# Depthwise double-convolution kernel: statistics accumulator moved to the first convolution's PSUM banks, im2row gather merged to two transfers per window, and per-slot engine order rearranged

A Trainium2 kernel in raw Bass, reviewed for correctness before it was run.

## The reference

~~~python
import numpy as np
import jax
import jax.numpy as jnp
def _softmax(x, axis=-1):
    return jax.nn.softmax(x, axis=axis)
def _gelu(x):
    return jax.nn.gelu(x, approximate=True)
def _silu(x):
    return jax.nn.silu(x)
def _sigmoid(x):
    return jax.nn.sigmoid(x)
def _layernorm(x, axis=-1, eps=1e-5):
    m = jnp.mean(x, axis=axis, keepdims=True)
    v = jnp.var(x, axis=axis, keepdims=True)
    return (x - m) / jnp.sqrt(v + eps)
def _scatter_add(tgt, idx, src, axis=0):
    return tgt.at[idx].add(src)
def _segment_sum(src, seg, n):
    return jax.ops.segment_sum(src, seg, n)
kernel_name = 'mk_conv_preact_d2_conv_nchw384_5fe62c'
def setup_inputs(seed: int = 0):
    np.random.seed(seed)
    _w = jnp.asarray
    def _rec_inputs():
        import jax
        import jax.numpy as jnp
        _gk = jax.random.key(seed)
        x = -0.0001836 + 1 * jax.random.normal(jax.random.fold_in(_gk, 1), (8, 384, 128, 128), jnp.float32)
        return x
    x = _rec_inputs()
    def _L0_conv_setup():
        import jax, jax.numpy as jnp
        import numpy as np
        from jax import lax
        C = 384
        key = jax.random.key(seed)
        k1, k2 = jax.random.split(key)
        x = jax.random.normal(k1, (16, C, 128, 128), dtype=jnp.float32)
        k = jax.random.normal(k2, (C, 1, 3, 3), dtype=jnp.float32)
        return {'x': x, 'k': k}
    _L0_conv_all = _L0_conv_setup()
    _L0_conv_in = {k: v for k, v in _L0_conv_all.items() if k in ('k', )}
    del _L0_conv_all
    def _L1_conv_setup():
        import jax, jax.numpy as jnp
        import numpy as np
        STRIDE = 1
        PAD = 3
        def _dwconv(x, w, stride, pad):
            C = x.shape[1]
            return jax.lax.conv_general_dilated(x, w, window_strides=(stride, stride), padding=[(pad, pad), (pad, pad)], dimension_numbers=('NCHW', 'OIHW', 'NCHW'), feature_group_count=C)
        key = jax.random.key(seed)
        k1, k2 = jax.random.split(key)
        x = jax.random.normal(k1, (16, 384, 64, 64), dtype=jnp.float32)
        k_sz = 7
        fan_out = 1 * k_sz * k_sz
        std = np.sqrt(2.0 / fan_out).astype(np.float32)
        weight = jax.random.normal(k2, (384, 1, k_sz, k_sz), dtype=jnp.float32) * std
        return {'x': x, 'weight': weight}
    _L1_conv_all = _L1_conv_setup()
    _L1_conv_in = {k: v for k, v in _L1_conv_all.items() if k in ('weight', )}
    del _L1_conv_all
    return {
        "x": x,
        "L0_conv_k": _L0_conv_in["k"],
        "L1_conv_weight": _L1_conv_in["weight"],
    }
def reference(x, L0_conv_k, L1_conv_weight):
    import jax
    import jax.numpy as jnp
    def _L0_conv_ref(x, k):
        import jax, jax.numpy as jnp
        import numpy as np
        from jax import lax
        C = 384
        return lax.conv_general_dilated(x, k, window_strides=(1, 1), padding=((1, 1), (1, 1)), rhs_dilation=(1, 1), dimension_numbers=('NCHW', 'OIHW', 'NCHW'), feature_group_count=C)
    def _L1_conv_ref(x, weight):
        import jax, jax.numpy as jnp
        import numpy as np
        STRIDE = 1
        PAD = 3
        def _dwconv(x, w, stride, pad):
            C = x.shape[1]
            return jax.lax.conv_general_dilated(x, w, window_strides=(stride, stride), padding=[(pad, pad), (pad, pad)], dimension_numbers=('NCHW', 'OIHW', 'NCHW'), feature_group_count=C)
        w_sym = (weight + jnp.rot90(weight, k=1, axes=(2, 3)) + jnp.rot90(weight, k=2, axes=(2, 3)) + jnp.rot90(weight, k=3, axes=(2, 3))) * 0.25
        return _dwconv(x, w_sym, STRIDE, PAD)
    def _gn(v, G=32, eps=1e-5):
        B_, C_, H_, W_ = v.shape
        g = v.reshape(B_, G, C_ // G, H_, W_)
        m = jnp.mean(g, axis=(2, 3, 4), keepdims=True)
        s = jnp.var(g, axis=(2, 3, 4), keepdims=True)
        return ((g - m) / jnp.sqrt(s + eps)).reshape(v.shape)
    def _ln_c(v, eps=1e-6):
        m = jnp.mean(v, axis=1, keepdims=True)
        s = jnp.var(v, axis=1, keepdims=True)
        return (v - m) / jnp.sqrt(s + eps)
    def _ln_t(v, eps=1e-5):
        m = jnp.mean(v, axis=-1, keepdims=True)
        s = jnp.var(v, axis=-1, keepdims=True)
        return (v - m) / jnp.sqrt(s + eps)
    def _to_tokens(v):
        B_, C_, H_, W_ = v.shape
        return v.reshape(B_, C_, H_ * W_).transpose(0, 2, 1)
    def _from_tokens(t, like):
        B_, C_, H_, W_ = like.shape
        return t.transpose(0, 2, 1).reshape(B_, C_, H_, W_)
    x = x + _L0_conv_ref(_gn(x), L0_conv_k)
    x = x + _L1_conv_ref(_gn(x), L1_conv_weight)
    return x
_drawn_inputs = setup_inputs
def setup_inputs(seed=0):
    import zlib
    import numpy as np
    out = dict(_drawn_inputs(seed))
    spreads = {}
    factors = {}
    for name, (base, spread) in spreads.items():
        noise = np.random.default_rng([zlib.crc32(name.encode()), seed]).standard_normal(out[name].shape)
        drawn = base * np.exp(spread * noise) if base else spread * noise
        out[name] = jnp.asarray(drawn.astype(out[name].dtype))
    for name, factor in factors.items():
        out[name] = (out[name] * factor).astype(out[name].dtype)
    return out
~~~

## The kernel before

This version passed the check below.

~~~python
from contextlib import ExitStack
import concourse.bass as bass
from concourse import mybir
F32, F16, BF16 = mybir.dt.float32, mybir.dt.float16, mybir.dt.bfloat16
ALU = mybir.AluOpType
ACT = mybir.ActivationFunctionType
AXX = mybir.AxisListType.X
P = 128
W = 128
GC = 12
NI = 4
CC = 4
CPU_ = GC // CC
RING = 4
BODY = RING * CPU_
AHEAD = 6
CONV2 = 4
K1, K2 = 3, 7
P1 = W + 4
O1 = 2
P2 = W + 4
O2 = 4
L1 = NI * P1
L2 = NI * P2 + 4
BL = 32
NB = P // BL
WIN = 42
HALO = 5
EDGE = 36
TERMS = 3
KW = TERMS * WIN
LANDED = 16 * TERMS * NB
CUT = 4
ZS, WS = 64.0, 256.0
EPS = 1e-5
Q = 32
QW = Q + K1 - 1
V1P = Q + QW - 1
V1 = V1P * K1 * 2
B1 = P * K1 * 2
R1 = QW * K1 * 2
V2P = WIN + BL - 1
V2 = V2P * K2
B2 = BL * K2
def conv_program(nc, x, k1_in, k2_in, out):
    G = x.shape[1] // GC
    HALVES = x.shape[0] // NI
    UNITS = G * HALVES
    NCH = UNITS * CPU_
    GCH = HALVES * CPU_
    assert HALVES == 2 and NCH % BODY == 0 and NCH >= 3 * BODY
    v1_all = nc.dram_tensor("v1_all", (G, GC * V1), F16, kind="Internal").ap()
    v2_all = nc.dram_tensor("v2_all", (G, 2 * GC * V2), F16, kind="Internal").ap()
    rows1 = nc.dram_tensor("rows1", (G * GC, Q, R1), F16, kind="Internal").ap()
    rows2 = nc.dram_tensor("rows2", (G, 2 * GC, WIN, B2), F16, kind="Internal").ap()
    with ExitStack() as ctx:
        def sb(name, shape, dt):
            return ctx.enter_context(nc.sbuf_tensor(name, shape, dt))
        def sem(name):
            return ctx.enter_context(nc.semaphore(name))
        X = sb("X", [P, RING, GC, NI, W], F32)
        H1 = sb("H1", [P, 2, 2, CC, L1], F16)
        H2 = sb("H2", [P, 2, 2, CC, L2], F16)
        BT = sb("BT", [P, 2, NB, CC, L2], F16)
        Z = sb("Z", [P, NI, CC * W], F32)
        DUMP = sb("DUMP", [P, 2, CC * W], BF16)
        BAND1 = sb("BAND1", [P, GC, B1], F16)
        BAND2 = sb("BAND2", [P, 2, GC, B2], F16)
        BN = sb("BN", [P, CPU_, NI, 6], F32)
        MQ1 = sb("MQ1", [P, NI, 2], F32)
        SS = sb("SS", [P, CPU_, NI, 2], F32)
        ST = sb("ST", [P, 2, NI, 2], F32)
        TMP = sb("TMP", [P, 2, 6, NI], F32)
        RB = sb("RB", [P, 2, 2, 2, NI], F32)
        SC = sb("SC", [P, 2, G], F32)
        ONES1 = sb("ONES1", [P, P], F32)
        ONES2 = sb("ONES2", [P, P], F32)
        PS = ctx.enter_context(nc.psum_tensor("PS", [P, 8, 512], F32))
        PA, PB = PS[:, 0:4, :], PS[:, 4:8, :]
        PST = PS[:, 7, 0:CPU_ * 2 * NI]
        wk = X[0:G, RING - 1, :, :, :].rearrange("g b c d -> g (b c d)")
        v1_sb = wk[:, 0:GC * V1 // 2].bitcast(F16)
        at = [GC * V1 // 2]
        def work(n):
            at[0] += n
            assert at[0] <= GC * NI * W
            return wk[:, at[0] - n:at[0]]
        NW1, NW2 = GC * K1 * K1, GC * K2 * K2
        w1_sb, w1_t = work(NW1), work(NW1)
        w2_sb, rot_a, rot_b = work(NW2), work(NW2), work(NW2)
        w2_sum = work(NW2)
        mx = work(2)
        inv = work(2)
        diag = work(2 * G)
        onesg = work(P)
        bt2 = BT[0:G, :, :, :, :].rearrange("g a b c d -> g (a b c d)")
        v2_sb = bt2[:, 0:2 * GC * V2]
        taps_loaded = [sem("taps_loaded1"), sem("taps_loaded2")]
        zeroed = sem("zeroed")
        prep = [sem("prep1"), sem("prep2")]
        scales_summed = sem("scales_summed")
        vectors_stored = [sem("vectors_stored1"), sem("vectors_stored2")]
        blocks_zeroed = sem("blocks_zeroed")
        passed = sem("passed")
        x_loaded = [sem(f"x_loaded{r}") for r in range(BODY)]
        stored = [sem(f"stored{r}") for r in range(BODY)]
        gathered = [sem(f"gathered{q}") for q in range(2)]
        rows1_cut = [sem("rows1_cut_first"), sem("rows1_cut_rest")]
        rows2_cut = [sem("rows2_cut_first"), sem("rows2_cut_rest")]
        band1_loaded = [sem(f"band1_loaded{c}") for c in range(CPU_)]
        band2_loaded = [sem(f"band2_loaded{k}") for k in range(2)]
        bn_done = sem("bn_done")
        mq_ready = sem("mq_ready")
        fin = [sem("fin1"), sem("fin2")]
        summed = [sem("summed1"), sem("summed2")]
        root = [sem("root1"), sem("root2")]
        normed = [sem("normed1"), sem("normed2")]
        hi_done = [sem("hi_done1"), sem("hi_done2")]
        lo_done = [sem("lo_done1"), sem("lo_done2")]
        conv1_done, conv2_done = sem("conv1_done"), sem("conv2_done")
        y_done = sem("y_done")
        squared = sem("squared")
        out_done = sem("out_done")
        bank_free = sem("bank_free")
        PREP = (3 + 3 + 2 * K1 + 1, 3 * (K2 + 1) + 3 + 3 + 2 * K2 + 1)
        FIN = 10
        def ring(n):
            return (n // CPU_) % RING
        def xs(n, img):
            c = n % CPU_
            return X[:, ring(n), c * CC:(c + 1) * CC, img, :]
        def flat32(tile):
            dims = " ".join("abcdef"[:len(tile.shape) - 1])
            return tile.rearrange(f"p {dims} -> p ({dims})").bitcast(F32)
        def part(H, n, which, img, off, pitch):
            return H[:, n % 2, which, :, off + img * pitch:off + img * pitch + W]
        def banks2(n):
            return PA if n in (NCH - CONV2, NCH - CONV2 + 2) else PB
        def walk(eng, slot):
            for t in range(-5, BODY):
                slot(t, lambda n: n)
            with eng.Fori(1, NCH // BODY - 1) as i:
                for t in range(BODY):
                    slot(t + BODY, lambda n: n - BODY + i * BODY)
            for t in range(NCH - BODY, NCH + 6):
                slot(t, lambda n: n)
        def wait_apart(eng, semaphore, value):
            eng.wait_ge(semaphore, value)
            if not isinstance(value, int):
                eng.sem_inc(passed, 1)
        def real(n):
            return 0 <= n < NCH
        block = ctx.enter_context(nc.Block())
        @block.sync
        def _(sp):
            sp.dma_start(w1_sb, k1_in.rearrange("(g c) o i j -> g (c o i j)", c=GC)).then_inc(taps_loaded[0], 16)
            sp.dma_start(w2_sb, k2_in.rearrange("(g c) o i j -> g (c o i j)", c=GC)).then_inc(taps_loaded[1], 16)
            def cut1(g0, g1):
                sp.dma_start(rows1[g0 * GC:g1 * GC],
                             bass.AP(v1_all.tensor, g0 * GC * V1 + (Q - 1) * 2 * K1,
                                     [[V1, (g1 - g0) * GC], [-2 * K1, Q], [1, R1]])).then_inc(rows1_cut[g0 > 0], 16)
            def cut2(g0, g1):
                sp.dma_start(rows2[g0:g1].rearrange("g c r k -> (g c) r k"),
                             bass.AP(v2_all.tensor, g0 * 2 * GC * V2 + (WIN - 1) * K2,
                                     [[V2, (g1 - g0) * 2 * GC], [-K2, WIN], [1, B2]])).then_inc(rows2_cut[g0 > 0], 16)
            def window(b):
                top = b * BL - HALO
                lo_row, hi_row = (0, EDGE) if b == 0 else (P - EDGE, P) if b == NB - 1 else (top, top + WIN)
                return lo_row, hi_row, lo_row - top
            def gather(n, k):
                q, which = n % 2, (0, 1, 0)[k]
                for b in (0, 2, 1, 3):
                    lo_row, hi_row, r0 = window(b)
                    first = TERMS * r0 + k
                    sp.dma_start(BT[first:first + TERMS * (hi_row - lo_row - 1) + 1:TERMS, q, b, :, :],
                                 H2[lo_row:hi_row, q, which, :, :]).then_inc(gathered[q], 16)
            def load(n, at):
                c, half = n % CPU_, (n // CPU_) % HALVES
                ch0 = (at(n - n % GCH) // GCH) * GC + c * CC
                for img in range(NI):
                    src = x[half * NI + img, bass.ds(ch0, CC), :, :].rearrange("c h w -> h c w")
                    sp.dma_start(xs(n, img), src).then_inc(x_loaded[n % BODY], 16)
            def slot(t, at):
                n = t + 2
                if real(n) and n % GCH < CPU_:
                    c = n % CPU_
                    g = at(n - c) // GCH
                    if n >= GCH:
                        if n == GCH:
                            sp.wait_ge(rows1_cut[1], 16)
                        wait_apart(sp, conv1_done, at(n) - CPU_ + 1)
                    elif n == 0:
                        sp.wait_ge(rows1_cut[0], 16)
                        sp.wait_ge(zeroed, 8)
                    for q in range(P // Q):
                        m0, m1 = max(q * Q - 1, 0), min((q + 1) * Q + 1, P)
                        k0 = (m0 - (q * Q - 1)) * 2 * K1
                        sp.dma_start(BAND1[q * Q:(q + 1) * Q, c * CC:(c + 1) * CC, m0 * 2 * K1:m1 * 2 * K1],
                                     rows1[bass.ds(g * GC + c * CC, CC), :, k0:k0 + (m1 - m0) * 2 * K1]
                                     .rearrange("c r k -> r c k")).then_inc(band1_loaded[c], 16)
                n = t
                if real(n) and n % GCH == 0:
                    g = at(n) // GCH
                    half = (n // GCH) % 2
                    if n == 0:
                        sp.wait_ge(prep[1], PREP[1])
                        sp.dma_start(v2_all, v2_sb).then_inc(vectors_stored[1], 16)
                        sp.wait_ge(vectors_stored[1], 16)
                        cut2(0, CUT)
                        sp.wait_ge(rows2_cut[0], 16)
                    elif n >= 2 * GCH:
                        if n == 2 * GCH:
                            sp.wait_ge(rows2_cut[1], (G // CUT - 1) * 16)
                        wait_apart(sp, conv2_done, at(n) - GCH)
                    for k, which in enumerate((0, 0, 1)):
                        sp.dma_start(BAND2[k:KW:TERMS, half, :, :],
                                     rows2[bass.ds(g, 1), which * GC:(which + 1) * GC, :, :]
                                     .rearrange("g c r k -> r (g c) k")).then_inc(band2_loaded[half], 16)
                if 0 < t < G // CUT:
                    cut2(t * CUT, (t + 1) * CUT)
                n = t - 3
                if real(n):
                    if n < 2:
                        sp.wait_ge(blocks_zeroed, 1)
                    else:
                        wait_apart(sp, conv2_done, at(n) - 1)
                    wait_apart(sp, hi_done[1], NI * at(n) + NI)
                    gather(n, 0)
                    gather(n, 2)
                    wait_apart(sp, lo_done[1], NI * at(n) + NI)
                    gather(n, 1)
                n = t + AHEAD
                if real(n) and n >= AHEAD - 3:
                    if n // CPU_ == RING - 1:
                        sp.wait_ge(vectors_stored[0], 16)
                        sp.wait_ge(vectors_stored[1], 16)
                        sp.wait_ge(scales_summed, 2)
                    if n >= BODY:
                        wait_apart(sp, stored[n % BODY], (at(n - n % BODY) // BODY) * (16 * NI))
                    load(n, at)
            for n in range(AHEAD - 3):
                load(n, lambda m: m)
            sp.wait_ge(prep[0], PREP[0])
            sp.dma_start(v1_all, v1_sb).then_inc(vectors_stored[0], 16)
            sp.wait_ge(vectors_stored[0], 16)
            cut1(0, 1)
            cut1(1, G)
            walk(sp, slot)
            for place in range(BODY):
                sp.wait_ge(stored[place], NCH // BODY * 16 * NI)
        @block.vector
        def _(dve):
            v = nc.vector
            done = [0, 0]
            w1v = w1_t.rearrange("g (c i j) -> g c i j", c=GC, i=K1)
            sq = lambda a: a.rearrange("g (c i j) -> g c i j", c=GC, i=K2)
            v1v = v1_sb.rearrange("g (c p j s) -> g c p j s", c=GC, p=V1P, j=K1)
            v2v = v2_sb.rearrange("g (s c p j) -> g s c p j", s=2, c=GC, p=V2P)
            def step(layer, ins):
                done[layer] += 1
                ins.then_inc(prep[layer], 1)
            def settle(layer):
                dve.wait_ge(prep[layer], done[layer])
            def add_rotations():
                prev = w2_sb
                for turn in range(3):
                    rot = (rot_a, rot_b, rot_a)[turn]
                    for i in range(K2):
                        step(1, v.tensor_copy(sq(rot)[:, :, i, :], sq(prev)[:, :, :, K2 - 1 - i]))
                    settle(1)
                    step(1, v.tensor_tensor(w2_sum, w2_sb if turn == 0 else w2_sum, rot, ALU.add))
                    settle(1)
                    prev = rot
            def prepare(layer):
                w, t, wt = ((w1_sb, w1_t, w1_t), (w2_sum, rot_b, rot_b))[layer]
                m, r = mx[:, layer:layer + 1], inv[:, layer:layer + 1]
                step(layer, v.tensor_scalar(t, w, -1.0, None, ALU.mult))
                settle(layer)
                step(layer, v.tensor_tensor(t, t, w, ALU.max))
                settle(layer)
                step(layer, v.reduce_max(m, t, AXX))
                settle(layer)
                step(layer, v.tensor_scalar(m, m, 1e-30, None, ALU.max))
                settle(layer)
                step(layer, v.reciprocal(r, m))
                settle(layer)
                step(layer, v.tensor_scalar(wt, w, r, WS, ALU.mult, ALU.mult))
                d = diag[:, layer * G:(layer + 1) * G]
                dve.wait_ge(zeroed, 4)
                step(layer, v.tensor_scalar(d, d, m, None, ALU.mult))
                settle(layer)
                if layer == 0:
                    rows = [(v1v[:, :, Q + 1 - dy, :, 0], v1v[:, :, Q + 1 - dy, :, 1], w1v[:, :, dy, :])
                            for dy in range(K1)]
                else:
                    rows = [(v2v[:, 0, :, WIN - K1 - dy, :], v2v[:, 1, :, WIN - K1 - dy, :], sq(wt)[:, :, dy, :])
                            for dy in range(K2)]
                    dve.wait_ge(zeroed, 11)
                for hi, lo, taps in rows:
                    step(layer, v.tensor_copy(hi, taps))
                settle(layer)
                for hi, lo, taps in rows:
                    step(layer, v.tensor_tensor(lo, taps, hi, ALU.subtract))
                assert done[layer] == PREP[layer]
            def take_scales(layer):
                dve.wait_ge(scales_summed, layer + 1)
                step(layer, v.tensor_scalar(SC[:, layer, :], PS[:, 7, layer * G:(layer + 1) * G],
                                            (1.0, 0.25)[layer] / (ZS * WS), None, ALU.mult))
                settle(layer)
            dve.wait_ge(taps_loaded[0], 16)
            prepare(0)
            take_scales(0)
            def finish(layer, u0, u):
                f, tmp, rb = fin[layer], TMP[:, layer], RB[:, layer, u0 % 2]
                mean, msq = ST[:, layer, :, 0], ST[:, layer, :, 1]
                steps = [0]
                def nxt(ins, wait=True):
                    steps[0] += 1
                    ins.then_inc(f, 1)
                    if wait:
                        dve.wait_ge(f, u * FIN + steps[0])
                dve.wait_ge(summed[layer], u + 1)
                if layer == 0:
                    nxt(v.tensor_copy(ST[:, 0, :, :], PST[:, 0:2 * NI].rearrange("p (i s) -> p i s", s=2)))
                else:
                    nxt(v.tensor_reduce(ST[:, 1, :, :], PST.rearrange("p (c i s) -> p i s c", c=CPU_, s=2), AXX,
                                        ALU.add))
                nxt(v.tensor_tensor(tmp[:, 0], mean, mean, ALU.mult))
                nxt(v.tensor_tensor(tmp[:, 1], msq, tmp[:, 0], ALU.subtract))
                nxt(v.tensor_scalar(tmp[:, 2], tmp[:, 1], 0.0, EPS, ALU.max, ALU.add))
                dve.wait_ge(root[layer], u + 1)
                nxt(v.reciprocal(tmp[:, 4], tmp[:, 3]))
                nxt(v.tensor_tensor(tmp[:, 0], tmp[:, 2], tmp[:, 4], ALU.mult))
                nxt(v.tensor_tensor(tmp[:, 1], tmp[:, 0], tmp[:, 4], ALU.mult))
                nxt(v.tensor_scalar(tmp[:, 5], tmp[:, 1], -0.5, 1.5, ALU.mult, ALU.add))
                nxt(v.scalar_tensor_tensor(rb[:, 0], tmp[:, 4], ZS, tmp[:, 5], ALU.mult, ALU.mult))
                nxt(v.scalar_tensor_tensor(rb[:, 1], mean, -1.0, rb[:, 0], ALU.mult, ALU.mult))
                assert steps[0] == FIN
            def add_conv2(n, at):
                if real(n):
                    c = n % CPU_
                    g = at(n - n % GCH) // GCH
                    dve.wait_ge(conv2_done, at(n) + 1)
                    for first, last, signal in ((CC - 1, CC, bank_free), (0, CC - 1, out_done)):
                        y = X[:, ring(n), c * CC + first:c * CC + last, :, :].rearrange("p c i w -> p (c i w)")
                        v.scalar_tensor_tensor(y, banks2(n)[:, first:last].rearrange("p b w -> p (b w)"),
                                               SC[:, 1, bass.ds(g, 1)], y, ALU.mult, ALU.add).then_inc(signal, 1)
            def slot(t, at):
                if t <= NCH:
                    add_conv2(t - 5, at)
                n = t - 3
                if real(n) and n % CPU_ == 0:
                    finish(1, n // CPU_, at(n) // CPU_)
                if real(n):
                    for img in range(NI):
                        m = NI * at(n) + img
                        dve.wait_ge(normed[1], m + 1)
                        dve.wait_ge(hi_done[1], m + 1)
                        v.tensor_tensor(part(H2, n, 1, img, O2, P2),
                                        Z[:, img, :].rearrange("p (c w) -> p c w", c=CC),
                                        part(H2, n, 0, img, O2, P2), ALU.subtract).then_inc(lo_done[1], 1)
                n = t + 1
                if real(n) and n % CPU_ == 0:
                    finish(0, n // CPU_, at(n) // CPU_)
                if t == 1:
                    take_scales(1)
                n = t
                if real(n):
                    c = n % CPU_
                    g = at(n - n % GCH) // GCH
                    dve.wait_ge(conv1_done, at(n) + 1)
                    for img in range(NI):
                        v.scalar_tensor_tensor(xs(n, img), PA[:, :, img * W:(img + 1) * W],
                                               SC[:, 0, bass.ds(g, 1)], xs(n, img), ALU.mult, ALU.add,
                                               accum_out=SS[:, c, img, 0:1]).then_inc(y_done, 1)
                n = t + 4
                if real(n):
                    c = n % CPU_
                    dve.wait_ge(x_loaded[n % BODY], (at(n - n % BODY) // BODY + 1) * (16 * NI))
                    for img in range(NI):
                        v.bn_stats(BN[:, c, img, :], xs(n, img)).then_inc(bn_done, 1)
                    if c == CPU_ - 1:
                        wait_apart(dve, bn_done, NI * at(n) + NI)
                        u = at(n - c) // CPU_
                        for img in range(NI):
                            v.bn_aggr(MQ1[:, img, :], BN[:, :, img, :]).then_inc(mq_ready, 1)
                        dve.wait_ge(mq_ready, u * (NI + 2) + NI)
                        v.tensor_tensor(TMP[:, 0, 0], MQ1[:, :, 0], MQ1[:, :, 0], ALU.mult).then_inc(mq_ready, 1)
                        dve.wait_ge(mq_ready, u * (NI + 2) + NI + 1)
                        v.tensor_tensor(MQ1[:, :, 1], MQ1[:, :, 1], TMP[:, 0, 0], ALU.add).then_inc(mq_ready, 1)
                if t > NCH:
                    add_conv2(t - 5, at)
                if t == -1:
                    dve.wait_ge(taps_loaded[1], 16)
                    add_rotations()
                if t == 0:
                    prepare(1)
            walk(dve, slot)
        @block.scalar
        def _(act):
            def normalise(layer, n, at):
                m = NI * at(n)
                if layer == 0:
                    if n == 0:
                        act.wait_ge(zeroed, 9)
                    if n >= 2:
                        wait_apart(act, conv1_done, at(n) - 1)
                for img in range(NI):
                    if layer == 1 and real(n + 3):
                        act.wait_ge(lo_done[0], m + 3 * NI + img + 1)
                    elif layer == 1:
                        act.wait_ge(lo_done[1], m - NI + img + 1)
                    elif real(n - 4):
                        act.wait_ge(lo_done[1], m - 4 * NI + img + 1)
                    elif n > 0:
                        act.wait_ge(lo_done[0], m - NI + img + 1)
                    rb = RB[:, layer, (n // CPU_) % 2]
                    if layer == 0:
                        nc.scalar.activation(part(H1, n, 0, img, O1, P1), xs(n, img), ACT.Identity,
                                             bias=rb[:, 1, img:img + 1],
                                             scale=rb[:, 0, img:img + 1]).then_inc(hi_done[0], 1)
                    nc.scalar.activation(Z[:, img, :].rearrange("p (c w) -> p c w", c=CC), xs(n, img),
                                         ACT.Identity, bias=rb[:, 1, img:img + 1],
                                         scale=rb[:, 0, img:img + 1]).then_inc(normed[layer], 1)
            def store(n, at):
                if real(n):
                    c, half = n % CPU_, (n // CPU_) % HALVES
                    ch0 = (at(n - n % GCH) // GCH) * GC + c * CC
                    wait_apart(act, bank_free, at(n) + 1)
                    wait_apart(act, out_done, at(n) + 1)
                    for img in range(NI):
                        dst = out[half * NI + img, bass.ds(ch0, CC), :, :].rearrange("c h w -> h c w")
                        act.dma_start(dst, xs(n, img)).then_inc(stored[n % BODY], 16)
            def take_root(layer, u):
                act.wait_ge(fin[layer], u * FIN + 4)
                nc.scalar.activation(TMP[:, layer, 3], TMP[:, layer, 2], ACT.Sqrt).then_inc(root[layer], 1)
            def slot(t, at):
                n = t - 1
                if real(n):
                    for img in range(NI):
                        act.wait_ge(y_done, NI * at(n) + img + 1)
                        if n > 0 or img >= 2:
                            act.wait_ge(squared, NI * at(n) + img - 1)
                        nc.scalar.activation(DUMP[:, img % 2].rearrange("p (c w) -> p c w", c=CC), xs(n, img), ACT.Square,
                                             accum_out=SS[:, n % CPU_, img, 1:2]).then_inc(squared, 1)
                if t <= NCH:
                    store(t - 5, at)
                n = t - 3
                if real(n):
                    if n % CPU_ == 0:
                        take_root(1, at(n) // CPU_)
                        act.wait_ge(fin[1], (at(n) // CPU_) * FIN + FIN)
                    normalise(1, n, at)
                if t > NCH:
                    store(t - 5, at)
                n = t + 1
                if real(n):
                    if n % CPU_ == 0:
                        take_root(0, at(n) // CPU_)
                        act.wait_ge(fin[0], (at(n) // CPU_) * FIN + FIN)
                    normalise(0, n, at)
            walk(act, slot)
        @block.gpsimd
        def _(pool):
            g = nc.gpsimd
            g.memset(v1_sb.bitcast(F32), 0.0).then_inc(zeroed, 1)
            g.memset(diag, 0.0).then_inc(zeroed, 1)
            pool.wait_ge(zeroed, 2)
            for k in range(2):
                d = diag[:, k * G:(k + 1) * G]
                g.affine_select(out=d, in_=d, compare_op=ALU.not_equal, fill=1.0, base=0, pattern=[[-1, G]],
                                channel_multiplier=1).then_inc(zeroed, 1)
            g.memset(onesg, 1.0).then_inc(zeroed, 1)
            g.memset(ONES1[:], 1.0 / P).then_inc(zeroed, 1)
            g.memset(ONES2[:], 1.0 / (GC * P * W)).then_inc(zeroed, 1)
            for whole in (BAND1[:], H1[:]):
                g.memset(flat32(whole), 0.0).then_inc(zeroed, 1)
            for whole in (H2[:], v2_sb):
                g.memset(flat32(whole), 0.0).then_inc(zeroed, 1)
            pool.wait_ge(zeroed, 11)
            def high_parts2(n, at):
                u = at(n - n % CPU_) // CPU_
                wait_apart(pool, fin[1], u * FIN + FIN)
                if n >= 2:
                    wait_apart(pool, gathered[n % 2], ((at(n) - n % 2) // 2) * LANDED)
                rb = RB[:, 1, (n // CPU_) % 2]
                for img in range(NI):
                    g.tensor_scalar(part(H2, n, 0, img, O2, P2), xs(n, img), rb[:, 0, img:img + 1],
                                    rb[:, 1, img:img + 1], ALU.mult, ALU.add).then_inc(hi_done[1], 1)
            def low_parts1(n, at):
                for img in range(NI):
                    wait_apart(pool, normed[0], NI * at(n) + img + 1)
                    wait_apart(pool, hi_done[0], NI * at(n) + img + 1)
                    g.tensor_tensor(part(H1, n, 1, img, O1, P1), Z[:, img, :].rearrange("p (c w) -> p c w", c=CC),
                                    part(H1, n, 0, img, O1, P1), ALU.subtract).then_inc(lo_done[0], 1)
            def slot(t, at):
                if real(t - 3):
                    high_parts2(t - 3, at)
                if real(t + 1):
                    low_parts1(t + 1, at)
                if t == 1:
                    pool.wait_ge(vectors_stored[1], 16)
                    g.memset(flat32(BT[:]), 0.0).then_inc(blocks_zeroed, 1)
            walk(pool, slot)
        @block.tensor
        def _(pe):
            mm = nc.tensor.matmul
            def spread_scales(layer):
                pe.wait_ge(prep[layer], PREP[layer])
                at = slice(layer * G, (layer + 1) * G)
                mm(PS[:, 7, at], onesg, diag[:, at], start=True, stop=True).then_inc(scales_summed, 1)
                pe.wait_ge(prep[layer], PREP[layer] + 1)
            pe.wait_ge(zeroed, 7)
            spread_scales(0)
            def slot(t, at):
                n = t
                for ch in range(CC):
                    if ch == 1:
                        u = t - 3
                        if real(u) and u % CPU_ == 0:
                            pe.wait_ge(squared, NI * at(u) + NI * CPU_)
                            if real(t - 5):
                                pe.wait_ge(bank_free, at(t - 5) + 1)
                            mm(PST, ONES2[:], SS[:].rearrange("p c i s -> p (c i s)"), start=True,
                               stop=True).then_inc(summed[1], 1)
                        u = t + 1
                        if real(u) and u % CPU_ == 0:
                            pe.wait_ge(mq_ready, (at(u) // CPU_ + 1) * (NI + 2))
                            if real(t - 5):
                                pe.wait_ge(bank_free, at(t - 5) + 1)
                            mm(PST[:, 0:2 * NI], ONES1[:], MQ1[:].rearrange("p i s -> p (i s)"), start=True,
                               stop=True).then_inc(summed[0], 1)
                    if not real(n):
                        continue
                    c = n % CPU_
                    if ch == 0:
                        pe.wait_ge(band1_loaded[c], (at(n - n % GCH) // GCH) * 64 + 64)
                        pe.wait_ge(lo_done[0], NI * at(n) + NI)
                        if n >= 1:
                            pe.wait_ge(y_done, NI * at(n))
                    band = BAND1[:, c * CC + ch, :].rearrange("p (m j s) -> p j s m", m=P, j=K1)
                    k = 0
                    for j in range(K1):
                        for which, ws in ((0, 0), (1, 0), (0, 1)):
                            data = H1[:, n % 2, which, ch, :].rearrange("p (i q) -> p i q", i=NI)
                            last = mm(PA[:, ch, :], band[:, j, ws, :], data[:, :, O1 - 1 + j:O1 - 1 + j + W],
                                      start=k == 0, stop=k == 3 * K1 - 1)
                            k += 1
                    if ch == CC - 1:
                        last.then_inc(conv1_done, 1)
                if t == 1:
                    spread_scales(1)
                n = t - 4
                if real(n):
                    c = n % CPU_
                    half = (n // GCH) % 2
                    pe.wait_ge(band2_loaded[half], (at(n - n % BODY) // BODY + 1) * (16 * TERMS))
                    pe.wait_ge(gathered[n % 2], ((at(n) - n % 2) // 2 + 1) * LANDED)
                    if n == NCH - CONV2:
                        pe.wait_ge(y_done, NI * NCH)
                    elif n > NCH - CONV2:
                        pe.wait_ge(out_done, n - 1)
                    elif n >= 1:
                        pe.wait_ge(out_done, at(n))
                    for ch in range(CC):
                        if ch == CC - 1:
                            if real(t - 3) and (t - 3) % CPU_ == 0:
                                pe.wait_ge(fin[1], (at(t - 3) // CPU_) * FIN + 1)
                            if real(t + 1) and (t + 1) % CPU_ == 0:
                                pe.wait_ge(fin[0], (at(t + 1) // CPU_) * FIN + 1)
                        band = BAND2[0:KW, half, c * CC + ch, :].rearrange("p (m j) -> p j m", m=BL)
                        for j in range(K2):
                            for b in range(NB):
                                rows = BT[0:KW, n % 2, b, ch, O2 - K2 // 2 + j:]
                                rows = bass.AP(rows.tensor, rows.offset, [rows.ap[0], [P2, NI], [1, W]])
                                last = mm(banks2(n)[b * BL:(b + 1) * BL, ch, :], band[:, j, :],
                                          rows, start=j == 0, stop=j == K2 - 1, tile_position=(0, b * BL))
                    last.then_inc(conv2_done, 1)
            walk(pe, slot)
def kernel(**inputs):
    import numpy as _np
    import concourse.bacc as _bacc
    from concourse import mybir as _mybir
    from concourse.bass_utils import run_bass_kernel_spmd as _run
    nc = _bacc.Bacc("TRN2", target_bir_lowering=False, num_devices=1)
    arrays, args = {}, []
    for name in ("x", "L0_conv_k", "L1_conv_weight"):
        a = _np.ascontiguousarray(inputs[name])
        arrays[f"in_{name}"] = a
        args.append(nc.dram_tensor(f"in_{name}", a.shape, _mybir.dt.from_np(a.dtype), kind="ExternalInput").ap())
    shape = tuple(inputs["x"].shape)
    args.append(nc.dram_tensor("out_y", shape, _mybir.dt.float32, kind="ExternalOutput").ap())
    conv_program(nc, *args)
    r = _run(nc, [arrays], core_ids=[0])
    return r.results[0]["out_y"]
~~~

## The change

The change shortens each pipeline slot. The gather of high and low parts becomes one paired transfer plus one high-only transfer per row window, with `BAND2` relaid to match. The group sums move out of the second convolution's bank 7 into bank 3 of the first, so the second convolution's result can be added in one VectorE instruction and `bank_free` goes away. Sums are issued at the end of a slot, normalisation finishes run first in the next slot, and stores are interleaved with normalisation on ScalarE.

~~~diff
--- before.py
+++ after.py
@@ -28,9 +28,9 @@
 HALO = 5
 EDGE = 36
 TERMS = 3
 KW = TERMS * WIN
-LANDED = 16 * TERMS * NB
+LANDED = 16 * 2 * NB
 CUT = 4
 ZS, WS = 64.0, 256.0
 EPS = 1e-5
 Q = 32
@@ -76,9 +76,9 @@
         ONES1 = sb("ONES1", [P, P], F32)
         ONES2 = sb("ONES2", [P, P], F32)
         PS = ctx.enter_context(nc.psum_tensor("PS", [P, 8, 512], F32))
         PA, PB = PS[:, 0:4, :], PS[:, 4:8, :]
-        PST = PS[:, 7, 0:CPU_ * 2 * NI]
+        PST = PS[:, CC - 1, 0:CPU_ * 2 * NI]
         wk = X[0:G, RING - 1, :, :, :].rearrange("g b c d -> g (b c d)")
         v1_sb = wk[:, 0:GC * V1 // 2].bitcast(F16)
         at = [GC * V1 // 2]
         def work(n):
@@ -120,9 +120,8 @@
         conv1_done, conv2_done = sem("conv1_done"), sem("conv2_done")
         y_done = sem("y_done")
         squared = sem("squared")
         out_done = sem("out_done")
-        bank_free = sem("bank_free")
         PREP = (3 + 3 + 2 * K1 + 1, 3 * (K2 + 1) + 3 + 3 + 2 * K2 + 1)
         FIN = 10
         def ring(n):
             return (n // CPU_) % RING
@@ -166,15 +165,22 @@
             def window(b):
                 top = b * BL - HALO
                 lo_row, hi_row = (0, EDGE) if b == 0 else (P - EDGE, P) if b == NB - 1 else (top, top + WIN)
                 return lo_row, hi_row, lo_row - top
-            def gather(n, k):
-                q, which = n % 2, (0, 1, 0)[k]
+            def gather_pairs(n):
+                q = n % 2
                 for b in (0, 2, 1, 3):
                     lo_row, hi_row, r0 = window(b)
-                    first = TERMS * r0 + k
-                    sp.dma_start(BT[first:first + TERMS * (hi_row - lo_row - 1) + 1:TERMS, q, b, :, :],
-                                 H2[lo_row:hi_row, q, which, :, :]).then_inc(gathered[q], 16)
+                    src = H2[lo_row:hi_row, q, 0, 0, :]
+                    both = bass.AP(src.tensor, src.offset, [src.ap[0], [CC * L2, 2], [1, CC * L2]])
+                    sp.dma_start(BT[2 * r0:2 * (r0 + hi_row - lo_row), q, b, :, :].rearrange("p c l -> p (c l)"),
+                                 both).then_inc(gathered[q], 16)
+            def gather_high(n):
+                q = n % 2
+                for b in (0, 2, 1, 3):
+                    lo_row, hi_row, r0 = window(b)
+                    sp.dma_start(BT[2 * WIN + r0:2 * WIN + r0 + hi_row - lo_row, q, b, :, :],
+                                 H2[lo_row:hi_row, q, 0, :, :]).then_inc(gathered[q], 16)
             def load(n, at):
                 c, half = n % CPU_, (n // CPU_) % HALVES
                 ch0 = (at(n - n % GCH) // GCH) * GC + c * CC
                 for img in range(NI):
@@ -211,25 +217,14 @@
                     elif n >= 2 * GCH:
                         if n == 2 * GCH:
                             sp.wait_ge(rows2_cut[1], (G // CUT - 1) * 16)
                         wait_apart(sp, conv2_done, at(n) - GCH)
-                    for k, which in enumerate((0, 0, 1)):
-                        sp.dma_start(BAND2[k:KW:TERMS, half, :, :],
+                    for places, which in ((slice(0, 2 * WIN, 2), 0), (slice(1, 2 * WIN, 2), 0), (slice(2 * WIN, KW), 1)):
+                        sp.dma_start(BAND2[places, half, :, :],
                                      rows2[bass.ds(g, 1), which * GC:(which + 1) * GC, :, :]
                                      .rearrange("g c r k -> r (g c) k")).then_inc(band2_loaded[half], 16)
                 if 0 < t < G // CUT:
                     cut2(t * CUT, (t + 1) * CUT)
-                n = t - 3
-                if real(n):
-                    if n < 2:
-                        sp.wait_ge(blocks_zeroed, 1)
-                    else:
-                        wait_apart(sp, conv2_done, at(n) - 1)
-                    wait_apart(sp, hi_done[1], NI * at(n) + NI)
-                    gather(n, 0)
-                    gather(n, 2)
-                    wait_apart(sp, lo_done[1], NI * at(n) + NI)
-                    gather(n, 1)
                 n = t + AHEAD
                 if real(n) and n >= AHEAD - 3:
                     if n // CPU_ == RING - 1:
                         sp.wait_ge(vectors_stored[0], 16)
@@ -237,8 +232,18 @@
                         sp.wait_ge(scales_summed, 2)
                     if n >= BODY:
                         wait_apart(sp, stored[n % BODY], (at(n - n % BODY) // BODY) * (16 * NI))
                     load(n, at)
+                n = t - 3
+                if real(n):
+                    if n < 2:
+                        sp.wait_ge(blocks_zeroed, 1)
+                    else:
+                        wait_apart(sp, conv2_done, at(n) - 1)
+                    wait_apart(sp, hi_done[1], NI * at(n) + NI)
+                    gather_high(n)
+                    wait_apart(sp, lo_done[1], NI * at(n) + NI)
+                    gather_pairs(n)
             for n in range(AHEAD - 3):
                 load(n, lambda m: m)
             sp.wait_ge(prep[0], PREP[0])
             sp.dma_start(v1_all, v1_sb).then_inc(vectors_stored[0], 16)
@@ -340,40 +345,31 @@
                 if real(n):
                     c = n % CPU_
                     g = at(n - n % GCH) // GCH
                     dve.wait_ge(conv2_done, at(n) + 1)
-                    for first, last, signal in ((CC - 1, CC, bank_free), (0, CC - 1, out_done)):
-                        y = X[:, ring(n), c * CC + first:c * CC + last, :, :].rearrange("p c i w -> p (c i w)")
-                        v.scalar_tensor_tensor(y, banks2(n)[:, first:last].rearrange("p b w -> p (b w)"),
-                                               SC[:, 1, bass.ds(g, 1)], y, ALU.mult, ALU.add).then_inc(signal, 1)
+                    y = X[:, ring(n), c * CC:(c + 1) * CC, :, :].rearrange("p c i w -> p (c i w)")
+                    v.scalar_tensor_tensor(y, banks2(n).rearrange("p b w -> p (b w)"),
+                                           SC[:, 1, bass.ds(g, 1)], y, ALU.mult, ALU.add).then_inc(out_done, 1)
             def slot(t, at):
+                n = t - 3
+                if real(n) and n % CPU_ == 0:
+                    finish(1, n // CPU_, at(n) // CPU_)
+                n = t + 1
+                if real(n) and n % CPU_ == 0:
+                    finish(0, n // CPU_, at(n) // CPU_)
+                if t == 1:
+                    take_scales(1)
                 if t <= NCH:
                     add_conv2(t - 5, at)
                 n = t - 3
-                if real(n) and n % CPU_ == 0:
-                    finish(1, n // CPU_, at(n) // CPU_)
                 if real(n):
                     for img in range(NI):
                         m = NI * at(n) + img
                         dve.wait_ge(normed[1], m + 1)
                         dve.wait_ge(hi_done[1], m + 1)
                         v.tensor_tensor(part(H2, n, 1, img, O2, P2),
                                         Z[:, img, :].rearrange("p (c w) -> p c w", c=CC),
                                         part(H2, n, 0, img, O2, P2), ALU.subtract).then_inc(lo_done[1], 1)
-                n = t + 1
-                if real(n) and n % CPU_ == 0:
-                    finish(0, n // CPU_, at(n) // CPU_)
-                if t == 1:
-                    take_scales(1)
-                n = t
-                if real(n):
-                    c = n % CPU_
-                    g = at(n - n % GCH) // GCH
-                    dve.wait_ge(conv1_done, at(n) + 1)
-                    for img in range(NI):
-                        v.scalar_tensor_tensor(xs(n, img), PA[:, :, img * W:(img + 1) * W],
-                                               SC[:, 0, bass.ds(g, 1)], xs(n, img), ALU.mult, ALU.add,
-                                               accum_out=SS[:, c, img, 0:1]).then_inc(y_done, 1)
                 n = t + 4
                 if real(n):
                     c = n % CPU_
                     dve.wait_ge(x_loaded[n % BODY], (at(n - n % BODY) // BODY + 1) * (16 * NI))
@@ -387,8 +383,17 @@
                         dve.wait_ge(mq_ready, u * (NI + 2) + NI)
                         v.tensor_tensor(TMP[:, 0, 0], MQ1[:, :, 0], MQ1[:, :, 0], ALU.mult).then_inc(mq_ready, 1)
                         dve.wait_ge(mq_ready, u * (NI + 2) + NI + 1)
                         v.tensor_tensor(MQ1[:, :, 1], MQ1[:, :, 1], TMP[:, 0, 0], ALU.add).then_inc(mq_ready, 1)
+                n = t
+                if real(n):
+                    c = n % CPU_
+                    g = at(n - n % GCH) // GCH
+                    dve.wait_ge(conv1_done, at(n) + 1)
+                    for img in range(NI):
+                        v.scalar_tensor_tensor(xs(n, img), PA[:, :, img * W:(img + 1) * W],
+                                               SC[:, 0, bass.ds(g, 1)], xs(n, img), ALU.mult, ALU.add,
+                                               accum_out=SS[:, c, img, 0:1]).then_inc(y_done, 1)
                 if t > NCH:
                     add_conv2(t - 5, at)
                 if t == -1:
                     dve.wait_ge(taps_loaded[1], 16)
@@ -397,69 +402,76 @@
                     prepare(1)
             walk(dve, slot)
         @block.scalar
         def _(act):
-            def normalise(layer, n, at):
+            def normalise2(n, at):
                 m = NI * at(n)
-                if layer == 0:
+                rb = RB[:, 1, (n // CPU_) % 2]
+                for img in range(NI):
+                    if real(n + 3):
+                        act.wait_ge(lo_done[0], m + 3 * NI + img + 1)
+                    else:
+                        act.wait_ge(lo_done[1], m - NI + img + 1)
+                    nc.scalar.activation(Z[:, img, :].rearrange("p (c w) -> p c w", c=CC), xs(n, img),
+                                         ACT.Identity, bias=rb[:, 1, img:img + 1],
+                                         scale=rb[:, 0, img:img + 1]).then_inc(normed[1], 1)
+            def normalise1(n, img, at):
+                m = NI * at(n)
+                rb = RB[:, 0, (n // CPU_) % 2]
+                if img == 0:
                     if n == 0:
                         act.wait_ge(zeroed, 9)
                     if n >= 2:
                         wait_apart(act, conv1_done, at(n) - 1)
-                for img in range(NI):
-                    if layer == 1 and real(n + 3):
-                        act.wait_ge(lo_done[0], m + 3 * NI + img + 1)
-                    elif layer == 1:
-                        act.wait_ge(lo_done[1], m - NI + img + 1)
-                    elif real(n - 4):
-                        act.wait_ge(lo_done[1], m - 4 * NI + img + 1)
-                    elif n > 0:
-                        act.wait_ge(lo_done[0], m - NI + img + 1)
-                    rb = RB[:, layer, (n // CPU_) % 2]
-                    if layer == 0:
-                        nc.scalar.activation(part(H1, n, 0, img, O1, P1), xs(n, img), ACT.Identity,
-                                             bias=rb[:, 1, img:img + 1],
-                                             scale=rb[:, 0, img:img + 1]).then_inc(hi_done[0], 1)
-                    nc.scalar.activation(Z[:, img, :].rearrange("p (c w) -> p c w", c=CC), xs(n, img),
-                                         ACT.Identity, bias=rb[:, 1, img:img + 1],
-                                         scale=rb[:, 0, img:img + 1]).then_inc(normed[layer], 1)
-            def store(n, at):
-                if real(n):
-                    c, half = n % CPU_, (n // CPU_) % HALVES
-                    ch0 = (at(n - n % GCH) // GCH) * GC + c * CC
-                    wait_apart(act, bank_free, at(n) + 1)
+                if real(n - 4):
+                    act.wait_ge(lo_done[1], m - 4 * NI + img + 1)
+                elif n > 0:
+                    act.wait_ge(lo_done[0], m - NI + img + 1)
+                nc.scalar.activation(part(H1, n, 0, img, O1, P1), xs(n, img), ACT.Identity,
+                                     bias=rb[:, 1, img:img + 1],
+                                     scale=rb[:, 0, img:img + 1]).then_inc(hi_done[0], 1)
+                nc.scalar.activation(Z[:, img, :].rearrange("p (c w) -> p c w", c=CC), xs(n, img),
+                                     ACT.Identity, bias=rb[:, 1, img:img + 1],
+                                     scale=rb[:, 0, img:img + 1]).then_inc(normed[0], 1)
+            def store(n, img, at):
+                c, half = n % CPU_, (n // CPU_) % HALVES
+                ch0 = (at(n - n % GCH) // GCH) * GC + c * CC
+                if img == 0:
                     wait_apart(act, out_done, at(n) + 1)
-                    for img in range(NI):
-                        dst = out[half * NI + img, bass.ds(ch0, CC), :, :].rearrange("c h w -> h c w")
-                        act.dma_start(dst, xs(n, img)).then_inc(stored[n % BODY], 16)
+                dst = out[half * NI + img, bass.ds(ch0, CC), :, :].rearrange("c h w -> h c w")
+                act.dma_start(dst, xs(n, img)).then_inc(stored[n % BODY], 16)
             def take_root(layer, u):
                 act.wait_ge(fin[layer], u * FIN + 4)
                 nc.scalar.activation(TMP[:, layer, 3], TMP[:, layer, 2], ACT.Sqrt).then_inc(root[layer], 1)
+            def square(n, at):
+                for img in range(NI):
+                    act.wait_ge(y_done, NI * at(n) + img + 1)
+                    if n > 0 or img >= 2:
+                        act.wait_ge(squared, NI * at(n) + img - 1)
+                    nc.scalar.activation(DUMP[:, img % 2].rearrange("p (c w) -> p c w", c=CC), xs(n, img), ACT.Square,
+                                         accum_out=SS[:, n % CPU_, img, 1:2]).then_inc(squared, 1)
             def slot(t, at):
-                n = t - 1
-                if real(n):
-                    for img in range(NI):
-                        act.wait_ge(y_done, NI * at(n) + img + 1)
-                        if n > 0 or img >= 2:
-                            act.wait_ge(squared, NI * at(n) + img - 1)
-                        nc.scalar.activation(DUMP[:, img % 2].rearrange("p (c w) -> p c w", c=CC), xs(n, img), ACT.Square,
-                                             accum_out=SS[:, n % CPU_, img, 1:2]).then_inc(squared, 1)
-                if t <= NCH:
-                    store(t - 5, at)
+                n = t - 3
+                if real(n) and n % CPU_ == 0:
+                    take_root(1, at(n) // CPU_)
+                n = t + 1
+                if real(n) and n % CPU_ == 0:
+                    take_root(0, at(n) // CPU_)
                 n = t - 3
                 if real(n):
                     if n % CPU_ == 0:
-                        take_root(1, at(n) // CPU_)
                         act.wait_ge(fin[1], (at(n) // CPU_) * FIN + FIN)
-                    normalise(1, n, at)
-                if t > NCH:
-                    store(t - 5, at)
+                    normalise2(n, at)
                 n = t + 1
-                if real(n):
-                    if n % CPU_ == 0:
-                        take_root(0, at(n) // CPU_)
-                        act.wait_ge(fin[0], (at(n) // CPU_) * FIN + FIN)
-                    normalise(0, n, at)
+                if real(n) and n % CPU_ == 0:
+                    act.wait_ge(fin[0], (at(n) // CPU_) * FIN + FIN)
+                for img in range(NI):
+                    if real(t + 1):
+                        normalise1(t + 1, img, at)
+                    if real(t - 5):
+                        store(t - 5, img, at)
+                if real(t):
+                    square(t, at)
             walk(act, slot)
         @block.gpsimd
         def _(pool):
             g = nc.gpsimd
@@ -511,34 +523,40 @@
                 mm(PS[:, 7, at], onesg, diag[:, at], start=True, stop=True).then_inc(scales_summed, 1)
                 pe.wait_ge(prep[layer], PREP[layer] + 1)
             pe.wait_ge(zeroed, 7)
             spread_scales(0)
+            def sums(t, at):
+                u = t - 2
+                if real(u) and u % CPU_ == 0:
+                    pe.wait_ge(squared, NI * at(u) + NI * CPU_)
+                    pe.wait_ge(y_done, NI * at(u) + NI * CPU_)
+                    mm(PST, ONES2[:], SS[:].rearrange("p c i s -> p (c i s)"), start=True,
+                       stop=True).then_inc(summed[1], 1)
+                u = t + 2
+                if real(u) and u % CPU_ == 0:
+                    pe.wait_ge(mq_ready, (at(u) // CPU_ + 1) * (NI + 2))
+                    if real(t):
+                        pe.wait_ge(y_done, NI * at(t) + NI)
+                    mm(PST[:, 0:2 * NI], ONES1[:], MQ1[:].rearrange("p i s -> p (i s)"), start=True,
+                       stop=True).then_inc(summed[0], 1)
+            def copied(t, at):
+                if real(t - 3) and (t - 3) % CPU_ == 0:
+                    pe.wait_ge(fin[1], (at(t - 3) // CPU_) * FIN + 1)
+                if real(t + 1) and (t + 1) % CPU_ == 0:
+                    pe.wait_ge(fin[0], (at(t + 1) // CPU_) * FIN + 1)
             def slot(t, at):
                 n = t
                 for ch in range(CC):
-                    if ch == 1:
-                        u = t - 3
-                        if real(u) and u % CPU_ == 0:
-                            pe.wait_ge(squared, NI * at(u) + NI * CPU_)
-                            if real(t - 5):
-                                pe.wait_ge(bank_free, at(t - 5) + 1)
-                            mm(PST, ONES2[:], SS[:].rearrange("p c i s -> p (c i s)"), start=True,
-                               stop=True).then_inc(summed[1], 1)
-                        u = t + 1
-                        if real(u) and u % CPU_ == 0:
-                            pe.wait_ge(mq_ready, (at(u) // CPU_ + 1) * (NI + 2))
-                            if real(t - 5):
-                                pe.wait_ge(bank_free, at(t - 5) + 1)
-                            mm(PST[:, 0:2 * NI], ONES1[:], MQ1[:].rearrange("p i s -> p (i s)"), start=True,
-                               stop=True).then_inc(summed[0], 1)
                     if not real(n):
                         continue
                     c = n % CPU_
                     if ch == 0:
                         pe.wait_ge(band1_loaded[c], (at(n - n % GCH) // GCH) * 64 + 64)
                         pe.wait_ge(lo_done[0], NI * at(n) + NI)
                         if n >= 1:
                             pe.wait_ge(y_done, NI * at(n))
+                    if ch == CC - 1:
+                        copied(t, at)
                     band = BAND1[:, c * CC + ch, :].rearrange("p (m j s) -> p j s m", m=P, j=K1)
                     k = 0
                     for j in range(K1):
                         for which, ws in ((0, 0), (1, 0), (0, 1)):
@@ -562,21 +580,19 @@
                         pe.wait_ge(out_done, n - 1)
                     elif n >= 1:
                         pe.wait_ge(out_done, at(n))
                     for ch in range(CC):
-                        if ch == CC - 1:
-                            if real(t - 3) and (t - 3) % CPU_ == 0:
-                                pe.wait_ge(fin[1], (at(t - 3) // CPU_) * FIN + 1)
-                            if real(t + 1) and (t + 1) % CPU_ == 0:
-                                pe.wait_ge(fin[0], (at(t + 1) // CPU_) * FIN + 1)
+                        if ch == CC - 1 and n == NCH - CONV2:
+                            copied(t, at)
                         band = BAND2[0:KW, half, c * CC + ch, :].rearrange("p (m j) -> p j m", m=BL)
                         for j in range(K2):
                             for b in range(NB):
                                 rows = BT[0:KW, n % 2, b, ch, O2 - K2 // 2 + j:]
                                 rows = bass.AP(rows.tensor, rows.offset, [rows.ap[0], [P2, NI], [1, W]])
                                 last = mm(banks2(n)[b * BL:(b + 1) * BL, ch, :], band[:, j, :],
                                           rows, start=j == 0, stop=j == K2 - 1, tile_position=(0, b * BL))
                     last.then_inc(conv2_done, 1)
+                sums(t, at)
             walk(pe, slot)
 def kernel(**inputs):
     import numpy as _np
     import concourse.bacc as _bacc
~~~

## The check

The check is the build for the chip, then a run in the instruction-level simulator with its race detector on. The run must end, and the outputs must be finite and agree with the reference within bounds. The ways it can end:

A. it passes
B. a data race: two accesses to the same memory (SBUF, PSUM or DRAM) that nothing orders, a PSUM bank conflict among them
C. a semaphore race: a wait that different increments can meet, or an increment or clear that is not ordered with a wait and can change what the wait sees
D. deadlock or hang: instructions wait on each other for ever, whether the build finds the cycle, the simulator stops, or the run times out
E. NaN or inf turns up in an output or on the way
F. wrong values: finite, but they differ from the reference by more than the check allows
G. a read of memory that was never written or still holds another tile's data, or an access out of bounds
H. the build refuses the kernel: no space, an operand or instruction that the hardware rules do not allow, or a check of the builder such as low-precision accumulation
I. the chip stops the program with an error

## The review, before the run

Constants: NCH=192, GCH=6, BODY=12. Slots run from -5 to 197, with slots 12..179 in the loop.

**PSUM bank 3 (highest risk).** It is now shared by conv1 channel 3, `PST`, and conv2 of chunks 188 and 190.
- `sums(t)` writes layer-2 sums when t%3==2 and layer-1 sums when t%3==1, so never both in one slot. Both wait for `y_done` ≥ 4t+4, so VectorE has finished reading conv1(t).
- `finish` reads `PST` in slot t+1. Conv1(t+1) reaches bank 3 only after `copied`, which waits for `fin` ≥ u*10+1, the increment on that read.
- At t=-2 no conv1(-1) exists to call `copied`. Conv1(0) waits for `lo_done[0]` ≥ 4, which follows `fin[0]` ≥ 10 through ScalarE and GpSimd.
- At the tail, sums(191) is followed by conv2(188). Its channel 3 calls `copied` at t=192 and waits for `fin[1]` ≥ 631.
- The Trainium skill's PSUM page makes any two engines on one bank and quadrant a collision; no unordered pair remains here.

**Banks 4–7.** Conv2(n) waits for `out_done` ≥ n. One increment per chunk now covers all four banks. The tail waits (188, 189, 190 for n=189..191) still match. `take_scales(1)` reads bank 7 before any conv2, and PE waits for `PREP[1]+1`.

**Gather counts.** Each chunk issues 4+4 DMAs of 16, which is 128 = `LANDED`. Chunk n+2 is gathered only after conv2(n), so two chunks never mix in one `gathered[q]` count. GpSimd rewrites H2 only after all earlier gathers of that parity have landed.

**Gather layout.** Paired rows 2r and 2r+1 hold high and low data; rows 84+r hold high data. `BAND2` puts high weights on rows 0..83 and low weights on 84..125, giving the same three products. Edge window 0 fills rows 10..81 and 89..124; window 3 fills 2..73 and 85..120. The rest stays zero from the `BT` memset.

**Paired transfer (least trust).** The destination is [2n, 2128], with n=42 or 36. The source is `[src.ap[0], [CC * L2, 2], [1, CC * L2]]`, so the shapes differ while sizes and flat order agree. Both sides step partitions only in dim 0. The skill's DMA page has the engine count divide both sides' outer dims, so those dims need not be equal; 42/84 gives 14 and 36/72 gives 12. A builder demanding equal shapes would refuse it.

**Deadlock.**
- VectorE slot t: `finish` needs sums(t-1) and the root that ScalarE now computes first. `add_conv2(t-5)` needs PE slot t-1. `lo2(t-3)` needs ScalarE and GpSimd work whose inputs are ready. y(t) needs conv1(t).
- Conv1(t) needs y(t-1), `lo_done[0]` for t, and the first step of `finish`, which precedes y(t) on VectorE.
- sums(t) needs square(t), the last ScalarE item of slot t, which needs only y(t).
- At t=1 `take_scales(1)` waits for `spread_scales(1)`. That follows conv1(1), which needs only slot-0 work.
- SP load(t+6) waits for store(t-6) from ScalarE slot t-1, which does not need gather(t-3).

**Reused SBUF.**
- `Z` alternates low1(t), norm2(t-3), lo2(t-3), norm1(t+1), each waiting for the last per image. From chunk 189 the fallback is `lo_done[1]` of the previous chunk.
- `SS` is rewritten by y(t+1) only after `finish(1)` saw `summed[1]`.
- `MQ1` and `BN` are rewritten only after the `summed[0]` wait or direct `mq_ready` waits.
- `RB` has two parities, and its readers finish before the second next unit.
- `H1` is guarded by `conv1_done` ≥ n-1.
- X ring 3 scratch is overwritten only after both vector stores and `scales_summed` ≥ 2.

**Numerics.** The terms are unchanged; only accumulation order differs. All 126 rows of `BAND2` and `BT` are written before use.

Chances: A 74%, B 6%, C 2%, D 4%, E 1%, F 3%, G 1%, H 8%, I 1%.

Forecast: A

## The result

The version passed the check. It also gave the right result on a Trainium2 chip.

## Why

The pass rests on the moved buffers having a full set of orderings, and each can be traced in the code.

**Bank 3.** `PST = PS[:, CC - 1, 0:CPU_ * 2 * NI]` puts the sums in the last bank of conv1. VectorE reads that bank in all four instructions of y(t), since each takes `PA[:, :, img * W:(img + 1) * W]`. Both branches of `sums` therefore wait for `y_done` to cover all four images of chunk t. In the layer-1 branch, without that wait PE could write bank 3 while VectorE still read it, and `start=True` would replace the conv1 result in the columns it writes (not run). In the layer-2 branch the wait for `squared` at the same count already implies it, because ScalarE squares an image only after its `y_done`.

In the other direction, conv1(t+1) reaches bank 3 only at `if ch == CC - 1:` followed by `copied(t, at)`, which waits for `fin` at u*10+1. That increment comes from the instruction that reads `PST`. Layer-2 sums fall in slots with t%3 = 2 and layer-1 sums in slots with t%3 = 1, so the two never share a slot.

Two ends need their own argument. The sums of slot -2 have no conv1 in slot -1 to call `copied`. Conv1(0) waits for `lo_done[0]` at 4, which needs normalised data and so the whole of `finish`. The sums of slot 191 are followed by conv2(188), which uses `PA`. The line `if ch == CC - 1 and n == NCH - CONV2:` gives that slot its wait, for `fin[1]` at 631.

**Engine order.** VectorE now runs `finish` before `add_conv2(t - 5, at)`. In code order on VectorE, the wait for `root` stands before the increment of `out_done`. The old ScalarE slot had `store`, which waits for `out_done`, before `take_root(1, ...)`. Had it stayed so, ScalarE would have waited for VectorE's `out_done` while VectorE waited for ScalarE's `root` (not run). The new slot puts both `take_root` calls first.

**Gather counts.** `gather_high` and `gather_pairs` issue four transfers each, so one chunk adds 8*16 = 128 to `gathered[q]`. `LANDED = 16 * 2 * NB` is 128. With the old 192, conv2(0) on PE would wait for 192. The next increments of that semaphore come from chunk 2, which SP gathers only after `conv2_done` reaches 1, so the run would stop (not run). Because of that same SP wait, two chunks never share a partial count.

**Layout.** The source pattern walks, for each row of `H2`, the high half and then the low half, `CC * L2` = 2128 elements each. The destination takes rows 2r and 2r+1 in that order. `BAND2` places high weights on rows 0..83 and low weights on 84..125, facing the high-only rows `2 * WIN + r0`. The three products per tap are those of the version before. Leaving the old interleave by three in `BAND2` would have paired weights with the wrong rows and given finite wrong values (not run).

**Bank 7.** Conv2 now has bank 7 without the running sums. Apart from conv2, only `spread_scales` still writes it, and the last read of that, `take_scales(1)` in slot 1, comes before conv2(0) in slot 4. With bank 7 free of sums, one `out_done` increment per chunk is enough and `bank_free` has no remaining user.

The builder accepted a copy whose two sides have different shapes and equal flat order. That settles these shapes only. The runs do not show whether any wait has slack, how near the errors come to the bounds, or whether the version is faster.

## On a chip

The case that would matter most on a chip is a meeting of PE and VectorE in bank 3, which the PSUM page of the Trainium skill describes as an error with wrong data. Here a run on a Trainium2 chip gave the right result; that is one outcome under one timing, and for other timings the case rests on the waits in the code.

## The review in hindsight

The forecast was right. The step that decided it was the walk over bank 3 with both ends: "At t=-2 no conv1(-1) exists to call `copied`" and "Its channel 3 calls `copied` at t=192 and waits for `fin[1]` ≥ 631." Those are the two slots where the regular pattern does not hold, and each was closed by a named semaphore value. The count of 128 against `LANDED` and the row ranges of the edge windows closed the gather.

Naming the paired transfer as the place of least trust was reasonable, because no printed line shows that the builder accepts unequal shapes.

One step is looser than it reads. The review says square(t) "needs only y(t)". ScalarE runs in order, so square(t) also stands behind `normalise1` of chunk t+1 and `store` of chunk t-5. The conclusion holds, because what those two need from VectorE in that slot, `fin[0]`, `lo_done[1]` and `out_done`, VectorE produces before y(t). That order is the part worth writing out. The review also passes quickly over the reason `take_root` had to move ahead of `store`, which is a place where the reordering could have locked up.

## What to carry to other kernels

When a small result moves into a PSUM bank that another loop uses, list the last reader before it, the next writer after it and any other engine's access to that bank in between, reads included, and do this again for the first and last trips, where the neighbour that carries the wait may not exist. When instructions are reordered on one engine, walk the partner engine's slot too, since an order that was safe before can become a circular wait. When transfers are merged, recompute the semaphore total per round and check the row order of both operands together.
